# A change to a kernel

A Trainium2 kernel in Tile for eight cores. Each change is traced through the code before it is run; then its result is given, and at the end why.

## The inputs

From the reference program:

~~~python
kernel_name = 'mk_hybrid_d1_jaxref_r8_ef69be'
~~~

The reference program's inputs, by name, type and shape, before any split over the cores:

~~~text
L0_attn_a_hidden_states: bfloat16 [2, 1024, 256]
L0_attn_a_Wq: bfloat16 [256, 256]
L0_attn_a_bq: bfloat16 [256]
L0_attn_a_Wk: bfloat16 [256, 256]
L0_attn_a_bk: bfloat16 [256]
L0_attn_a_Wv: bfloat16 [256, 256]
L0_attn_a_bv: bfloat16 [256]
L0_attn_a_Wo: bfloat16 [256, 256]
L0_attn_a_bo: bfloat16 [256]
L0_attn_b_wq: bfloat16 [256, 256]
L0_attn_b_wk: bfloat16 [256, 64]
L0_attn_b_wv: bfloat16 [256, 64]
L0_attn_b_wo: bfloat16 [256, 256]
L0_ffn_w_gate: bfloat16 [256, 1024]
L0_ffn_w_up: bfloat16 [256, 1024]
L0_ffn_w_down: bfloat16 [1024, 256]
~~~

## The kernel

This version passes the check below.

~~~python
from contextlib import ExitStack, nullcontext
import ml_dtypes
import numpy as np
from concourse import bass, mybir
from concourse.libnrt import (
    PhysicalAddress,
    get_dma_mask_from_physical,
    logical_to_physical_core_id,
)
F32 = mybir.dt.float32
BF16 = mybir.dt.bfloat16
F16 = mybir.dt.float16
I32 = mybir.dt.int32
AF = mybir.ActivationFunctionType
OP = mybir.AluOpType
ENG = mybir.EngineType
P = 128
D = 256
H = 32
HD = 8
EPS = 1e-5
SCALE = 1.0 / float(np.sqrt(8.0))
GROUPS = [list(range(8))]
KVW = 208
def input_shard_spec():
    return {"L0_attn_a_hidden_states": ("core_a", None, None)}
def _peer(arm, rank):
    base = arm.logical - arm.logical % 8
    me = int(arm) % 128
    ph = logical_to_physical_core_id(base + rank, arm.node_id_4, trn_type="TRN2") % 128
    return PhysicalAddress.from_phys(ph), get_dma_mask_from_physical(me, ph)
def _split_engines(masks):
    n = 16 // len(masks)
    taken, out = 0, []
    for m in masks:
        free = [e for e in range(16) if (m & ~taken) >> e & 1][:n]
        assert len(free) == n
        s = sum(1 << e for e in free)
        taken |= s
        out.append(s)
    return out, n
def kernel(tc, ins, outs):
    nc = tc.nc
    V, A, G, T, S = nc.vector, nc.scalar, nc.gpsimd, nc.tensor, nc.sync
    x_in = ins["L0_attn_a_hidden_states"]
    out = outs[0]
    bf = ml_dtypes.bfloat16
    j = np.arange(P)[:, None]
    i = np.arange(P)[None, :]
    eye = np.eye(P, dtype=np.float32)
    negd0 = np.where(j < i, -1e10, 0.0).astype(np.float32)
    keep0 = (j >= i).astype(np.float32)
    keep1 = (j < i).astype(np.float32)
    c_tab = nc.inline_tensor(np.concatenate([eye, negd0, keep0, keep1], axis=1).astype(bf), name="ctab")
    c_eyeh = nc.inline_tensor(eye.astype(np.float16), name="eyeh")
    keepw = np.stack([keep1 if (k % 4) > 0 else np.ones_like(keep1) for k in range(8)]).astype(bf)
    c_keepw = nc.inline_tensor(keepw, name="keepw")
    blk = (np.arange(P)[:, None] // HD == np.arange(16)[None, :]).astype(bf)
    c_blk = nc.inline_tensor(blk, name="blk")
    jrow = np.tile(np.repeat(3 - np.arange(4), 64), 2).reshape(1, 512)
    c_j = nc.inline_tensor(np.ascontiguousarray(np.broadcast_to(jrow, (P, 512)).astype(np.int32)), name="jtab")
    with ExitStack() as es:
        cp = es.enter_context(tc.sbuf_pool(name="const", bufs=1))
        wp = es.enter_context(tc.sbuf_pool(name="work", bufs=2))
        pp = es.enter_context(tc.sbuf_pool(name="probs", bufs=4))
        ps_s = es.enter_context(tc.psum_pool(name="ps_s", bufs=2))
        ps_m = es.enter_context(tc.psum_pool(name="ps_m", bufs=2))
        ps_pv = es.enter_context(tc.psum_pool(name="ps_pv", bufs=2))
        pid = S.partition_id()
        xt = cp.tile([P, 8, D], BF16, name="xt")
        xrows = x_in[0]
        def load_x(s):
            base = ((pid + s) % 4) * 256
            S.dma_start(
                out=xt[:, 2 * s : 2 * s + 2, :],
                in_=xrows[bass.ds(base, 256), :].rearrange("(t p) f -> p t f", p=P),
            )
        def load_w(eng, name, cols):
            t = cp.tile([P, 2, cols], BF16, name="w_" + name)
            eng.dma_start(out=t[:], in_=ins[name].rearrange("(k p) c -> p k c", p=P))
            return t
        def load_col(eng, name):
            t = cp.tile([P, 2], BF16, name="c_" + name)
            with nc.allow_non_contiguous_dma(reason="bias columns"):
                eng.dma_start(out=t[:], in_=ins[name].rearrange("(k p) -> p k", p=P))
            return t
        def load_row(eng, name):
            t = cp.tile([P, D], BF16, name="r_" + name)
            eng.dma_start(out=t[:], in_=ins[name][:].partition_broadcast(P))
            return t
        blkm = cp.tile([P, 16], BF16, name="blkm")
        A.dma_start(out=blkm[:], in_=c_blk[:, :])
        wq = load_w(A, "L0_attn_a_Wq", D)
        load_x(0)
        identh_t = cp.tile([P, P], F16, name="identh")
        S.dma_start(out=identh_t[:], in_=c_eyeh[:, :])
        identh = identh_t[:]
        wk = load_w(S, "L0_attn_a_Wk", D)
        bqc = load_col(S, "L0_attn_a_bq")
        bkc = load_col(S, "L0_attn_a_bk")
        wv = load_w(S, "L0_attn_a_Wv", D)
        bvb = load_row(S, "L0_attn_a_bv")
        load_x(1)
        load_x(2)
        load_x(3)
        xh = cp.tile([64, 4, D], BF16, name="xh")
        S.dma_start(out=xh[:], in_=xrows[bass.ds((pid % 4) * 256, 256), :].rearrange("(a p) f -> p a f", p=64))
        bob = load_row(S, "L0_attn_a_bo")
        wg = load_w(S, "L0_ffn_w_gate", 1024)
        wu = load_w(S, "L0_ffn_w_up", 1024)
        wd = cp.tile([P, 2, 4, D], BF16, name="wd")
        S.dma_start(out=wd[:], in_=ins["L0_ffn_w_down"].rearrange("(g p j) c -> p g j c", g=2, p=P))
        jt = cp.tile([P, 512], I32, name="jt")
        S.dma_start(out=jt[:], in_=c_j[:, :])
        wqb0 = load_w(S, "L0_attn_b_wq", D)
        wkb0 = load_w(S, "L0_attn_b_wk", 64)
        wvb = load_w(S, "L0_attn_b_wv", 64)
        ct = cp.tile([P, 4, P], BF16, name="ct")
        S.dma_start(out=ct[:], in_=c_tab[:, :].rearrange("p (a f) -> p a f", a=4))
        ident, nd0, kp0, kp1 = (ct[:, a, :] for a in range(4))
        kpw_t = cp.tile([P, P], BF16, name="kpw_t")
        S.dma_start(out=kpw_t[:], in_=c_keepw[bass.ds(pid, 1), :, :].rearrange("o p f -> (o p) f"))
        woh = cp.tile([P, 2, D], BF16, name="woh")
        wobh = cp.tile([P, 2, D], BF16, name="wobh")
        woa_v = ins["L0_attn_a_Wo"].rearrange("(k i d) n -> i k d n", i=2, d=8)
        wob_v = ins["L0_attn_b_wo"].rearrange("(v c i d) n -> c i v d n", v=8, c=2, i=2)
        for i2 in range(2):
            for c2 in range(2):
                S.dma_start(out=woh[c2 * 64 : c2 * 64 + 64, i2, :], in_=woa_v[i2, c2 * 8 : c2 * 8 + 8])
                S.dma_start(out=wobh[c2 * 64 : c2 * 64 + 64, i2, :], in_=wob_v[c2, i2])
        mhalf = cp.tile([P, 1], F32, name="mhalf")
        G.memset(mhalf[:], -0.5)
        epst = cp.tile([P, 1], F32, name="epst")
        V.memset(epst[:], EPS)
        warm = cp.tile([P, 1], F32, name="warm")
        A.activation(warm[:], epst[:], AF.Sqrt)
        msk = cp.tile([P, 16, 64], BF16, name="msk")
        V.tensor_copy(msk[:], blkm[:].unsqueeze(2).to_broadcast([P, 16, 64]))
        def evac_T(src, n=P, dst=None, tag="xnT"):
            pst = ps_m.tile([P, 2, P], F16, name="ps_t", tag="m")
            for c in range(2):
                T.transpose(pst[:, c, :], src[:, c * P : (c + 1) * P], identh)
            if dst is None:
                dst = wp.tile([P, 2, n], F16, name="xT", tag=tag + str(n))[:]
            V.tensor_copy(dst, pst[:, :, 0:n])
            return dst
        xn_pad = [cp.tile([P, D], F16, name="xn_pad%d" % k) for k in range(3)]
        cT_pad = [cp.tile([P, 192], F16, name="cT_pad%d" % k) for k in range(2)]
        hb_pad = [cp.tile([P, 9 * 64], BF16, name="hb_pad%d" % k) for k in range(2)]
        turn = {"xn": 0, "cT": 0, "hb": 0}
        def padded(kind, tiles):
            turn[kind] += 1
            return tiles[turn[kind] % len(tiles)]
        def stats(xa, n):
            st = wp.tile([n, 6], F32, name="st", tag="st")
            V.bn_stats(st[:], xa)
            mv = wp.tile([n, 2], F32, name="mv", tag="mv")
            V.bn_aggr(mv[:], st[:])
            return mv
        def rstd_pool(mv, n):
            ve = wp.tile([n, 1], F32, name="ve", tag="ve")
            V.tensor_scalar(ve[:], mv[:, 1:2], EPS, None, OP.add)
            r = wp.tile([n, 1], F32, name="r", tag="r")
            G.tensor_tensor(r[:], ve[:], mhalf[0:n, :], OP.pow)
            return r
        def rstd_act(mv, n):
            sd = wp.tile([n, 1], F32, name="sd", tag="sd")
            A.activation(sd[:], mv[:, 1:2], AF.Sqrt, bias=epst[:])
            r = wp.tile([n, 1], F32, name="ra", tag="ra")
            V.reciprocal(r[:], sd[:])
            return r
        def normed(xa, mv, r, n):
            xn = wp.tile([P, D], F16, name="xn", tag="xn") if n == P else padded("xn", xn_pad)
            V.tensor_scalar(xn[0:n], xa, mv[:, 0:1], r[:], OP.subtract, OP.mult)
            return xn[:]
        KT = [cp.tile([P, 8, P], BF16, name="KT%d" % c) for c in range(2)]
        VA = cp.tile([P, 8, H, 9], BF16, name="VA")
        QB = [[cp.tile([P, 16, P], BF16, name="QB%d%d" % (h, c)) for c in range(2)] for h in range(2)]
        xbo = cp.tile([64, 4, D], F32, name="xbo")
        def expand_q(dst, q, tok):
            V.tensor_tensor(dst[:, :, tok], q[:, tok].unsqueeze(1).to_broadcast([P, 16, 64]), msk[:], OP.mult)
        HALF = (slice(0, 64), slice(64, P))
        def proj_q(t, xnT, c, eng):
            psq = ps_m.tile([P, P], F32, name="psq", tag="m")
            for kt in range(2):
                T.matmul(psq[:], wq[:, kt, c * P : (c + 1) * P], xnT[:, kt, :], start=kt == 0, stop=kt == 1)
            qs = wp.tile([P, P], BF16, name="qs", tag="qs")
            if eng is A:
                A.activation(qs[:], psq[:], AF.Identity, bias=bqf[:, c : c + 1])
            else:
                V.tensor_scalar(qs[:], psq[:], bqf[:, c : c + 1], None, OP.add)
            return qs
        def proj_k(t, xnT, cs):
            psk = ps_m.tile([P, 2, P], F32, name="psk", tag="m")
            for c in cs:
                for kt in range(2):
                    T.matmul(psk[:, c, :], wk[:, kt, c * P : (c + 1) * P], xnT[:, kt, :],
                             start=kt == 0, stop=kt == 1)
                V.tensor_scalar(KT[c][:, t, :], psk[:, c, :], bkf[:, c : c + 1], None, OP.add)
        def proj_v(t, xnT):
            psv = ps_m.tile([P, D], F32, name="psv", tag="m")
            for kt in range(2):
                T.matmul(psv[:], xnT[:, kt, :], wv[:, kt, :], start=kt == 0, stop=kt == 1)
            V.tensor_tensor(VA[:, t, :, 0:8], psv[:].rearrange("p (h d) -> p h d", d=8),
                            bvb[:].rearrange("p (h d) -> p h d", d=8), OP.add)
        bqf = cp.tile([P, 2], F32, name="bqf")
        bkf = cp.tile([P, 2], F32, name="bkf")
        def scores(u):
            sp = ps_s.tile([P, 1024], F32, name="sp", tag="s")
            neg = u["neg"]
            for b in range(2):
                q = u["q"](b)
                dst = sp[:, b * 512 : b * 512 + 512]
                if len(q.shape) == 3:
                    qdst = dst.rearrange("p (h t) -> p h t", h=q.shape[1])
                else:
                    qdst = dst.rearrange("p (v h t) -> p v h t", v=q.shape[1], h=q.shape[2])
                T.matmul(qdst, u["kt"], q, start=True, stop=neg is None)
                if neg is not None:
                    T.matmul(dst.rearrange("p (h t) -> p h t", t=64), ident,
                             neg.unsqueeze(1).to_broadcast([P, 8, 64]), start=False, stop=True)
            u["pr"] = pp.tile([P, 1024], BF16, name="pr", tag="p")
            A.activation(u["pr"][:], sp[:], AF.Exp, scale=SCALE)
            if u["keep"] is not None:
                pr3 = u["pr"][:].rearrange("p (h t) -> p h t", t=64)
                V.tensor_tensor(pr3, pr3, u["keep"].unsqueeze(1).to_broadcast([P, 16, 64]), OP.mult)
        def weigh(u):
            for k in range(8):
                T.matmul(u["out"](k), u["pr"][:, k * P : (k + 1) * P], u["v"](k),
                         start=u["first"] and k == 0, stop=u["last"], skip_group_check=True)
        pending = []
        chains = []
        def advance():
            room = 520
            for ch in list(chains):
                if ch not in chains:
                    continue
                for _ in range(2 if ch["urgent"] else 1):
                    if ch["cost"] is not None and ch["cost"] <= room:
                        room -= ch["cost"]
                        ch["cost"] = next(ch["gen"], None)
                if ch["cost"] is None:
                    chains.remove(ch)
        def finish(*names):
            for ch in list(chains) if names else chains[::-1]:
                if not names or ch["name"] in names:
                    for _ in ch["gen"]:
                        pass
                    chains.remove(ch)
        def push(u, lag=2):
            if u is not None:
                scores(u)
                pending.append(u)
            while len(pending) > (lag if u is not None else 0):
                w = pending.pop(0)
                weigh(w)
                if w["after"] is not None:
                    name, gen, urgent = w["after"]()
                    chains.append(dict(name=name, gen=gen, urgent=urgent, cost=0))
            if u is not None:
                advance()
            else:
                finish()
        def attn_out(parts, w, xres):
            rl = wp.tile([P, 16], F32, name="rlh", tag="rlh")
            cx = wp.tile([P, 16, 8], F16, name="cxh", tag="cxh")
            for sl, pv in parts:
                V.reciprocal(rl[sl, :], pv[:, :, 8])
            for sl, pv in parts:
                V.tensor_tensor(cx[sl], pv[:, :, 0:8], rl[sl, :].unsqueeze(2).to_broadcast([pv.shape[0], 16, 8]), OP.mult)
            yield 70
            pst = ps_m.tile([P, P], F16, name="ps_c", tag="m")
            T.transpose(pst[:], cx[:].rearrange("p h d -> p (h d)"), identh)
            cT = padded("cT", cT_pad)
            V.tensor_copy(cT[:, 0:P], pst[:])
            yield 260
            pso = ps_m.tile([P, D], F32, name="pso", tag="m")
            for i2 in range(2):
                T.matmul(pso[:], cT[:, i2 * 64 : i2 * 64 + P], w[:, i2, :], start=i2 == 0, stop=i2 == 1)
            x1 = wp.tile([64, D], F32, name="x1", tag="x1", bufs=4)
            V.tensor_tensor(x1[:], pso[0:64], xres, OP.add)
            return x1
        def ln_T(x1, dst=None):
            mv = stats(x1, 64)
            r = rstd_pool(mv, 64)
            xn = normed(x1, mv, r, 64)
            yield 0
            yield 0
            yield 130
            return evac_T(xn, 64, dst)
        wg4 = wg[:].rearrange("p k (g q j) -> p k g j q", g=2, j=4)
        wu4 = wu[:].rearrange("p k (g q j) -> p k g j q", g=2, j=4)
        def ffn(x1, dst, silu=False):
            hT = yield from ln_T(x1)
            pg = ps_m.tile([P, 2, 4, 64], F32, name="pg", tag="m")
            pu = ps_m.tile([P, 2, 4, 64], F32, name="pu", tag="m")
            fl = lambda t: t[:].rearrange("p g j q -> p (g j q)")
            new = lambda name, dt=F32: wp.tile([P, 2, 4, 64], dt, name=name, tag=name)
            ga = new("ga")
            for dst_ps, w4 in ((pg, wg4), (pu, wu4)):
                for g in range(2):
                    yield 260
                    for jj in range(4):
                        for kt in range(2):
                            T.matmul(dst_ps[:, g, jj, :], w4[:, kt, g, jj, :], hT[:, kt, :],
                                     start=kt == 0, stop=kt == 1)
                if dst_ps is pg:
                    if silu:
                        A.activation(fl(ga), fl(pg), AF.Silu)
                    else:
                        th = new("th")
                        A.activation(fl(th), fl(pg), AF.Tanh, scale=0.5)
                        V.scalar_tensor_tensor(fl(ga), fl(th), 1.0, fl(pg), OP.add, OP.mult)
            hh = new("hh")
            V.tensor_tensor(fl(hh), fl(ga), fl(pu), OP.mult)
            ke = new("ke", I32)
            V.scalar_tensor_tensor(fl(ke), fl(hh).bitcast(I32), 0x7FFFFFFC, jt[:], OP.bitwise_and, OP.bitwise_or)
            kf = ke[:].bitcast(F32)
            mx = wp.tile([P, 2, 2, 64], F32, name="mx", tag="mx")
            V.tensor_tensor(mx[:], kf[:, :, 0:2, :], kf[:, :, 2:4, :], OP.max)
            mn = wp.tile([P, 2, 2, 64], F32, name="mn", tag="mn")
            V.tensor_tensor(mn[:], kf[:, :, 0:2, :], kf[:, :, 2:4, :], OP.min)
            lo = wp.tile([P, 3, 2, 64], F32, name="lo", tag="lo")
            V.tensor_tensor(lo[:, 0], mx[:, :, 0, :], mx[:, :, 1, :], OP.min)
            V.tensor_tensor(lo[:, 1], mn[:, :, 0, :], mn[:, :, 1, :], OP.max)
            V.tensor_tensor(lo[:, 2], lo[:, 0], lo[:, 1], OP.max)
            mk = new("mk")
            V.tensor_tensor(mk[:], kf, lo[:, 2].unsqueeze(2).to_broadcast([P, 2, 4, 64]), OP.is_ge)
            hb = padded("hb", hb_pad)
            V.tensor_tensor(hb[:, 0:512], fl(hh), fl(mk), OP.mult)
            for _ in range(5):
                yield 0
            pd = ps_m.tile([P, D], F32, name="pd", tag="m")
            for m in range(8):
                if m % 2 == 0:
                    yield 260
                T.matmul(pd[:], hb[:, m * 64 : m * 64 + P], wd[:, m // 4, m % 4, :], start=m == 0, stop=m == 7)
            if silu:
                V.tensor_tensor(dst, pd[0:64], x1, OP.add)
            else:
                V.scalar_tensor_tensor(dst, pd[0:64], 0.5, x1, OP.mult, OP.add)
        mv0 = stats(xt[:, 0, :], P)
        r0 = rstd_act(mv0, P)
        xT0 = evac_T(normed(xt[:, 0, :], mv0, r0, P), P)
        mv1 = stats(xt[:, 1, :], P)
        r1 = rstd_act(mv1, P)
        V.tensor_copy(bqf[:], bqc[:])
        V.tensor_copy(bkf[:], bkc[:])
        for c in range(2):
            qs0 = proj_q(0, xT0, c, A)
            proj_k(0, xT0, (c,))
            expand_q(QB[0][c], qs0, HALF[0])
            expand_q(QB[0][c], qs0, HALF[1])
        V.memset(VA[:, 0, :, 8:9], 1.0)
        proj_v(0, xT0)
        V.memset(VA[:, 1:8, :, 8:9], 1.0)
        tile_T = {}
        def prep(t):
            mv, r = (mv1, r1) if t == 1 else (None, None)
            if mv is None:
                mv = stats(xt[:, t, :], P)
                r = rstd_pool(mv, P)
            xT = evac_T(normed(xt[:, t, :], mv, r, P), P, tag="xnT1" if t == 1 else "xnT")
            tile_T[t] = xT
            proj_k(t, xT, (0, 1))
            proj_v(t, xT)
        prep(1)
        wqb = cp.tile([P, 2, 2, P], BF16, name="wqb")
        wkb = cp.tile([P, 2, P], BF16, name="wkb")
        kv_own = [cp.tile([P, KVW], BF16, name="kv_own%d" % h) for h in range(2)]
        kv_in = [cp.tile([P, 3, KVW], BF16, name="kv_in%d" % h) for h in range(2)]
        x2 = cp.tile([64, 4, D], F32, name="x2")
        XT2 = [cp.tile([P, 2, P], F16, name="XT2_%d" % h) for h in range(2)]
        QB2 = [[cp.tile([P, 16, P], BF16, name="QC%d%d" % (h, c)) for c in range(2)] for h in range(2)]
        gath = [cp.tile([64, 8, D], BF16, name="gath%d" % k) for k in range(4)]
        def prep_rest():
            for k in range(4):
                G.tensor_tensor(xbo[:, k, :], xh[:, k, :], bob[0:64, :], OP.add)
            for kt in range(2):
                for t in range(2):
                    G.tensor_copy(
                        wqb[:, kt, t, :].rearrange("p (i v d) -> p i v d", i=2, d=8),
                        wqb0[:, kt, :].rearrange("p (v t i d) -> p t i v d", t=2, i=2, d=8)[:, t],
                    )
            for u in range(2):
                G.tensor_copy(wkb[:, :, u * 64 : u * 64 + 64], wkb0[:])
            for h in range(2):
                G.memset(kv_own[h][:], 1.0)
            for k in range(3):
                G.memset(xn_pad[k][64:P, :], 0.0)
            for k in range(2):
                G.memset(cT_pad[k][:, P:], 0.0)
                G.memset(hb_pad[k][:, 512:], 0.0)
            for gt in gath:
                G.memset(gt[:], 0.0)
        def exchange_kv(h):
            with tc.collective(replica_groups=GROUPS, shared_outs=[kv_in[h][:]], sems=1, alternate_barrier_sems=True) as cc:
                for arm in tc.SwitchCoreId([ENG.Pool], n=128):
                    me = arm.logical % 8
                    b, r = me // 4, me % 4
                    peers = [(s, _peer(arm, b * 4 + (r - s) % 4)) for s in (1, 2, 3)]
                    masks, n = _split_engines([m for _, (_, m) in peers])
                    cc.remote_dma_fused([
                        bass.RemoteDMATransfer(
                            dma_engine_mask=mk, srcs=[kv_own[h][:]],
                            dsts=[bass.Dst(kv_in[h][:, s - 1, :], rid=pa.rid, pnc=pa.pnc, write_sem=cc.sems[0].sem)],
                            alu_op=bass.HOSTGEN_ALU_COPY,
                        )
                        for (s, (pa, _)), mk in zip(peers, masks)
                    ])
                cc.wait_inc(cc.sems[0], 3 * n, acquire=[kv_in[h][:]])
        def send_out(h, src):
            with tc.collective(replica_groups=GROUPS, shared_outs=[gath[h][:]], sems=1, alternate_barrier_sems=True) as cc:
                for arm in tc.SwitchCoreId([ENG.Pool], n=128):
                    me = arm.logical % 8
                    pa, mask = _peer(arm, 0)
                    cc.remote_dma_fused([
                        bass.RemoteDMATransfer(
                            dma_engine_mask=mask, srcs=[src],
                            dsts=[bass.Dst(gath[h][:, me, :], rid=pa.rid, pnc=pa.pnc, write_sem=cc.sems[0].sem)],
                            alu_op=bass.HOSTGEN_ALU_COPY,
                        )
                    ])
                    if me == 0:
                        base = arm.logical - me
                        n = 0
                        for rr in range(8):
                            phs = logical_to_physical_core_id(base + rr, arm.node_id_4, trn_type="TRN2") % 128
                            n += bin(get_dma_mask_from_physical(phs, int(arm) % 128)).count("1")
                        cc.wait_inc(cc.sems[0], n, acquire=[gath[h][:]])
            ov = out[:, :, :].flatten().rearrange("(k p f) -> p k f", k=8, p=256)
            S.dma_start(out=ov[h * 64 : h * 64 + 64], in_=gath[h][:])
        def kv_b(h):
            xT = XT2[h]
            ps = ps_m.tile([P, 512], F32, name="pskv", tag="m")
            for kt in range(2):
                T.matmul(ps[:, 0:P], wkb[:, kt, :], xT[:, kt, :], start=kt == 0, stop=kt == 1)
            for kt in range(2):
                T.matmul(ps[:, P : P + 64], xT[:, kt, :], wvb[:, kt, :], start=kt == 0, stop=kt == 1)
            V.tensor_copy(kv_own[h][:, 0:P], ps[:, 0:P])
            V.tensor_copy(kv_own[h][:, P : P + 72].rearrange("p (v e) -> p v e", e=9)[:, :, 0:8],
                          ps[:, P : P + 64].rearrange("p (v d) -> p v d", d=8))
            exchange_kv(h)
        def q_b(k):
            h, tok = k // 2, HALF[k % 2]
            psq = ps_m.tile([P, 2, 64], F32, name="psq2", tag="m")
            for c in range(2):
                for kt in range(2):
                    T.matmul(psq[:, c, :], wqb[:, kt, c, :], XT2[h][:, kt, tok], start=kt == 0, stop=kt == 1)
            qs = wp.tile([P, 2, 64], BF16, name="qs2", tag="qs2")
            V.tensor_copy(qs[:], psq[:])
            for c in range(2):
                V.tensor_tensor(QB2[h][c][:, :, tok], qs[:, c, :].unsqueeze(1).to_broadcast([P, 16, 64]), msk[:], OP.mult)
        def units_a(k, t, pv):
            h, tok = k // 2, HALF[k % 2]
            for c in range(2):
                yield dict(
                    q=lambda b, c=c: QB[h][c][:, b * 8 : b * 8 + 8, tok],
                    kt=KT[c][:, t, :],
                    v=lambda j, c=c: VA[:, t, c * 16 + 2 * j : c * 16 + 2 * j + 2, :].rearrange("p h e -> p (h e)"),
                    out=lambda j, c=c: pv[:, c * 8 + j, :],
                    first=t == 0 and c == 0, last=t == 7, neg=None, keep=None,
                    after=(lambda: (("a", k), after_a(k, pv), k == 3)) if t == 7 and c == 1 else None,
                )
        def after_a(k, pv):
            h, tok = k // 2, HALF[k % 2]
            x1 = yield from attn_out([(HALF[0], pv[0:64, :, 0:9]), (HALF[1], pv[64:P, :, 9:18])], woh, xbo[:, k, :])
            yield from ffn(x1[:], x2[:, k, :])
            yield from ln_T(x2[:, k, :], XT2[h][:, :, tok])
            if k % 2 == 1:
                yield 200
                finish(("a", k - 1))
                kv_b(h)
            yield 130
            q_b(k)
        def new_pv():
            return ps_pv.tile([P, 16, 18], F32, name="pv", tag="pv")
        pva = [new_pv(), new_pv()]
        for t in range(4):
            prep(t + 2)
            for k in range(2):
                for u in units_a(k, t, pva[k]):
                    push(u)
        prep(6)
        prep(7)
        prep_rest()
        for k in range(2):
            if k == 1:
                for c in range(2):
                    qs1 = proj_q(1, tile_T[1], c, V)
                    expand_q(QB[1][c], qs1, HALF[0])
                    expand_q(QB[1][c], qs1, HALF[1])
            for t in range(4, 8):
                for u in units_a(k, t, pva[k]):
                    push(u)
        for k in range(2, 4):
            pv = new_pv()
            for t in range(8):
                for u in units_a(k, t, pv):
                    push(u)
        pvb = [ps_pv.tile([P, 2, 16, 9], F32, name="pvb%d" % h, tag="pv") for h in range(2)]
        def units_b(k, kh, slot, first, last):
            h, tok = k // 2, HALF[k % 2]
            src = kv_own[kh][:] if slot == 0 else kv_in[kh][:, slot - 1, :]
            va = src[:, P : P + 72].rearrange("p (v e) -> p v e", e=9)
            keep = None
            if slot == 0 and kh <= h:
                keep = (kp0 if kh == h else kp1)[:, tok]
            elif slot == 3 and h == 0 and kh == 1:
                keep = kpw_t[:, tok]
            neg = None
            if k == 0 and kh == 0 and slot == 0:
                neg, keep = nd0[:, tok], None
            for c in range(2):
                qv = QB2[h][c][:].rearrange("p (i v) t -> p v i t", i=2)
                yield dict(
                    q=lambda b, qv=qv: qv[:, b * 4 : b * 4 + 4, :, tok],
                    kt=src[:, 0:P], v=lambda j: va[:, j, :],
                    out=lambda j, c=c: pvb[h][:, k % 2, c * 8 + j, :],
                    first=first and c == 0, last=last, neg=neg, keep=keep,
                    after=(lambda: (("b", k), after_b(k), k == 2)) if last and c == 1 else None,
                )
        def after_b(k):
            x3 = yield from attn_out([(slice(0, P), pvb[k // 2][:, k % 2])], wobh, x2[:, k, :])
            ob = wp.tile([64, D], BF16, name="ob", tag="ob")
            yield from ffn(x3[:], ob[:], silu=k == 3)
            send_out(k, ob[:])
        started = set()
        for k, kh in ((0, 0), (1, 0), (2, 0), (0, 1), (1, 1), (2, 1), (3, 0), (3, 1)):
            for n, slot in enumerate((1, 2, 3, 0) if kh == 0 else (0, 1, 2, 3)):
                finish(("a", k), ("a", 0), ("a", 1))
                if kh == 1:
                    finish(("a", 2), ("a", 3))
                for u in units_b(k, kh, slot, k // 2 not in started, kh == 1 and n == 3):
                    push(u)
                started.add(k // 2)
        push(None)
~~~

## The check

Each version is built for the chip and then run in the instruction-level simulator with its race detector on. The run must end, and the outputs must be finite and agree with the reference within bounds. A version can fail by a data race, a semaphore race, a deadlock, NaN or inf, wrong values, a read of memory that it has not written, or a refusal by the build. The simulator fills memory that was never written with NaN and refuses most reads of bytes that still belong to an earlier tile. Tile gives a tile its slot at its first write; tiles of one tag take their slots in the order in which the code first writes them, while other ready work may be reordered; a deadlock over slots is found when the kernel is built.

## Change 1, to the kernel above

~~~diff
--- before.py
+++ after.py
@@ -231,22 +231,28 @@
         pending = []
         chains = []
         def advance():
-            room = 520
+            room = 420
             for ch in list(chains):
                 if ch not in chains:
                     continue
-                for _ in range(2 if ch["urgent"] else 1):
-                    if ch["cost"] is not None and ch["cost"] <= room:
-                        room -= ch["cost"]
-                        ch["cost"] = next(ch["gen"], None)
-                if ch["cost"] is None:
-                    chains.remove(ch)
+                ch["wait"] -= 1
+                if ch["wait"] <= 0 and (ch["cost"] <= room or ch["urgent"]):
+                    room -= ch["cost"]
+                    step = next(ch["gen"], None)
+                    if step is None:
+                        chains.remove(ch)
+                    else:
+                        ch["wait"], ch["cost"] = step
         def finish(*names):
-            for ch in list(chains) if names else chains[::-1]:
-                if not names or ch["name"] in names:
-                    for _ in ch["gen"]:
-                        pass
-                    chains.remove(ch)
+            while any(not names or ch["name"] in names for ch in chains):
+                for ch in chains[::-1]:
+                    if ch in chains and next(ch["gen"], None) is None:
+                        chains.remove(ch)
+        lock = [None]
+        def hold(me):
+            while lock[0] is not None and lock[0] is not me:
+                yield 1, 0
+            lock[0] = me
         def push(u, lag=2):
             if u is not None:
                 scores(u)
@@ -256,7 +262,7 @@
                 weigh(w)
                 if w["after"] is not None:
                     name, gen, urgent = w["after"]()
-                    chains.append(dict(name=name, gen=gen, urgent=urgent, cost=0))
+                    chains.append(dict(name=name, gen=gen(urgent), urgent=urgent, cost=0, wait=0))
             if u is not None:
                 advance()
             else:
@@ -268,12 +274,12 @@
                 V.reciprocal(rl[sl, :], pv[:, :, 8])
             for sl, pv in parts:
                 V.tensor_tensor(cx[sl], pv[:, :, 0:8], rl[sl, :].unsqueeze(2).to_broadcast([pv.shape[0], 16, 8]), OP.mult)
-            yield 70
+            yield 2, 70
             pst = ps_m.tile([P, P], F16, name="ps_c", tag="m")
             T.transpose(pst[:], cx[:].rearrange("p h d -> p (h d)"), identh)
             cT = padded("cT", cT_pad)
             V.tensor_copy(cT[:, 0:P], pst[:])
-            yield 260
+            yield 1, 260
             pso = ps_m.tile([P, D], F32, name="pso", tag="m")
             for i2 in range(2):
                 T.matmul(pso[:], cT[:, i2 * 64 : i2 * 64 + P], w[:, i2, :], start=i2 == 0, stop=i2 == 1)
@@ -284,14 +290,13 @@
             mv = stats(x1, 64)
             r = rstd_pool(mv, 64)
             xn = normed(x1, mv, r, 64)
-            yield 0
-            yield 0
-            yield 130
+            yield 4, 130
             return evac_T(xn, 64, dst)
         wg4 = wg[:].rearrange("p k (g q j) -> p k g j q", g=2, j=4)
         wu4 = wu[:].rearrange("p k (g q j) -> p k g j q", g=2, j=4)
-        def ffn(x1, dst, silu=False):
+        def ffn(x1, dst, silu=False, urgent=False):
             hT = yield from ln_T(x1)
+            yield from hold(hT)
             pg = ps_m.tile([P, 2, 4, 64], F32, name="pg", tag="m")
             pu = ps_m.tile([P, 2, 4, 64], F32, name="pu", tag="m")
             fl = lambda t: t[:].rearrange("p g j q -> p (g j q)")
@@ -299,7 +304,8 @@
             ga = new("ga")
             for dst_ps, w4 in ((pg, wg4), (pu, wu4)):
                 for g in range(2):
-                    yield 260
+                    if not urgent or (dst_ps is pg and g == 0):
+                        yield 1, 260
                     for jj in range(4):
                         for kt in range(2):
                             T.matmul(dst_ps[:, g, jj, :], w4[:, kt, g, jj, :], hT[:, kt, :],
@@ -311,6 +317,7 @@
                         th = new("th")
                         A.activation(fl(th), fl(pg), AF.Tanh, scale=0.5)
                         V.scalar_tensor_tensor(fl(ga), fl(th), 1.0, fl(pg), OP.add, OP.mult)
+            lock[0] = None
             hh = new("hh")
             V.tensor_tensor(fl(hh), fl(ga), fl(pu), OP.mult)
             ke = new("ke", I32)
@@ -328,13 +335,14 @@
             V.tensor_tensor(mk[:], kf, lo[:, 2].unsqueeze(2).to_broadcast([P, 2, 4, 64]), OP.is_ge)
             hb = padded("hb", hb_pad)
             V.tensor_tensor(hb[:, 0:512], fl(hh), fl(mk), OP.mult)
-            for _ in range(5):
-                yield 0
+            yield 6, 0
+            yield from hold(hT)
             pd = ps_m.tile([P, D], F32, name="pd", tag="m")
             for m in range(8):
-                if m % 2 == 0:
-                    yield 260
+                if m % 2 == 0 and m > 0 and not urgent:
+                    yield 1, 260
                 T.matmul(pd[:], hb[:, m * 64 : m * 64 + P], wd[:, m // 4, m % 4, :], start=m == 0, stop=m == 7)
+            lock[0] = None
             if silu:
                 V.tensor_tensor(dst, pd[0:64], x1, OP.add)
             else:
@@ -460,18 +468,18 @@
                     v=lambda j, c=c: VA[:, t, c * 16 + 2 * j : c * 16 + 2 * j + 2, :].rearrange("p h e -> p (h e)"),
                     out=lambda j, c=c: pv[:, c * 8 + j, :],
                     first=t == 0 and c == 0, last=t == 7, neg=None, keep=None,
-                    after=(lambda: (("a", k), after_a(k, pv), k == 3)) if t == 7 and c == 1 else None,
+                    after=(lambda: (("a", k), lambda urgent: after_a(k, pv, urgent), k == 3)) if t == 7 and c == 1 else None,
                 )
-        def after_a(k, pv):
+        def after_a(k, pv, urgent):
             h, tok = k // 2, HALF[k % 2]
             x1 = yield from attn_out([(HALF[0], pv[0:64, :, 0:9]), (HALF[1], pv[64:P, :, 9:18])], woh, xbo[:, k, :])
-            yield from ffn(x1[:], x2[:, k, :])
+            yield from ffn(x1[:], x2[:, k, :], urgent=urgent)
             yield from ln_T(x2[:, k, :], XT2[h][:, :, tok])
             if k % 2 == 1:
-                yield 200
+                yield 1, 200
                 finish(("a", k - 1))
                 kv_b(h)
-            yield 130
+            yield 1, 130
             q_b(k)
         def new_pv():
             return ps_pv.tile([P, 16, 18], F32, name="pv", tag="pv")
@@ -484,6 +492,7 @@
         prep(6)
         prep(7)
         prep_rest()
+        es.enter_context(tc.manual_schedule(engines={ENG.PE, ENG.Activation}))
         for k in range(2):
             if k == 1:
                 for c in range(2):
@@ -518,12 +527,12 @@
                     kt=src[:, 0:P], v=lambda j: va[:, j, :],
                     out=lambda j, c=c: pvb[h][:, k % 2, c * 8 + j, :],
                     first=first and c == 0, last=last, neg=neg, keep=keep,
-                    after=(lambda: (("b", k), after_b(k), k == 2)) if last and c == 1 else None,
+                    after=(lambda: (("b", k), lambda urgent: after_b(k, urgent), k == 2)) if last and c == 1 else None,
                 )
-        def after_b(k):
+        def after_b(k, urgent):
             x3 = yield from attn_out([(slice(0, P), pvb[k // 2][:, k % 2])], wobh, x2[:, k, :])
             ob = wp.tile([64, D], BF16, name="ob", tag="ob")
-            yield from ffn(x3[:], ob[:], silu=k == 3)
+            yield from ffn(x3[:], ob[:], silu=k == 3, urgent=urgent)
             send_out(k, ob[:])
         started = set()
         for k, kh in ((0, 0), (1, 0), (2, 0), (0, 1), (1, 1), (2, 1), (3, 0), (3, 1)):
~~~

### Trace

1. The diff in order.
   - `advance` gets `room = 420`, a per-chain `wait`, and an urgent bypass.
   - `finish` becomes a round robin over `chains[::-1]`; `lock` and `hold` are new.
   - `push` builds `gen(urgent)` with `wait=0`.
   - `attn_out`, `ln_T` and `ffn` yield pairs. `ffn` takes the lock around `pg`/`pu` and around `pd` (PSUM tag "m", two slots), and skips yields when urgent.
   - `after_a`, `after_b` and the `after` lambdas carry `urgent`.
   - `tc.manual_schedule(engines={ENG.PE, ENG.Activation})` is entered after `prep_rest()`.
   - No buffer, shape, operand, tag or semaphore is new.

2. Protocol of the generators. Every remaining `yield` in the chains' generators gives a pair: `2, 70`, `1, 260`, `4, 130`, `6, 0`, `1, 200`, `1, 130`, and `1, 0` in `hold`. `ch["wait"], ch["cost"] = step` always unpacks, and `next(..., None) is None` means exhausted only. The lambdas bind `k` and `pv` of their own generator call, so no late binding occurs.

3. Could `finish` re-enter a running generator? `after_a(1)` calls `finish(("a", k - 1))`; if ("a",0) were still listed, the loop would call `next` on ("a",1) itself, which Python refuses. The times decide. Let S be the push that appends chain 0. Without contention a chain does attention output at 1, `ps_c` at 3, `pso` at 4, the `hT` evacuation at 8, `pg` and `pu` at 9 to 12, `pd` at 18 to 21, the last evacuation at 25, then `kv_b` (odd k) and `q_b`.

4. Chain 1 starts at S+8, takes the lock at S+16, and releases it at S+20. Chain 0 reaches `hold` at S+18, yields `1, 0`, takes the lock at S+21, does `pd` at 21 to 24, evacuates at 28 and ends at 29. Chain 1 does `pd` at 26 to 29, evacuates at 33 and reaches `finish` at 34, when chain 0 is already gone. The inner `any` is false, so no re-entry occurs.

5. The other pair is chain 2 with urgent chain 3. Chain 2 starts at S+24. Its `pso` is delayed at 28 and 29, because 130 + 260 leaves 30, so it runs at 30. Its `hT` comes at 34, `hb` at 38, `pd` at 44 to 47, evacuation at 51, end at 52. Chain 3 starts at S+40: `pso` at 44 by the bypass, `hT` at 48, all of `pg` and `pu` at 49, `pd` at 55, evacuation at 59, `kv_b` at 60. Chain 2 is gone by eight pushes.

6. Reads of b data. The b units begin about S+38. Unit (0, 0) needs `q_b(0)` (29) and `kv_b(0)` (34). Unit (1, 0) at 46 needs `q_b(1)` (35). Unit (2, 0) at 54 needs chain 2 (52). Unit (0, 1) at 62 needs `kv_own[1]` (60). Were any late, the `finish` calls drive it first, since they loop until the named chains leave.

7. Can the lock spin for ever? `hold` returns once `lock[0]` is None. The holder is always a listed chain, and both `advance` and `finish` step it. In `finish` all chains move, not only the named ones, so a holder outside the names also progresses. `lock[0] = None` follows both the `pu` loop and the `pd` loop. The same `hT` object serves as `me` both times, and no path leaves `ffn` while holding. This closes.

8. PSUM slots under fixed PE order. An open tile across a yield is `pg`, `pu` or `pd`. `pg` is evacuated by Tanh and `scalar_tensor_tensor`, or by Silu where `silu` is set, before `pu` is first written, so under the lock at most one "m" tile is unfinished across any yield. Every other user (`ps_c`, `pso`, `ps_t`, `psq2`, `pskv`, `psq`) is written and copied out between two yields, so it cycles through the second slot. Hence no later PE instruction is needed to free a slot for an earlier one. Without the lock two open tiles could block a third, and that is the case it excludes.

9. Banks and bits. `pg` and `pu` are 2·4·64·4 = 2048 bytes, one bank each. Their eight groups per tile run one after another, each closed before the next opens, as the Trainium skill's PSUM page requires where `first_mm` clears a whole bank. `pd` is one group in its own bank. The interleaved work sits in other tiles, hence other banks. The "pv" slots: `pvb[0]` is first written near S+40, and chain 2's attention output read `pv` at 25; `pvb[1]` near 56, with chain 3's read at 41.

10. The padded tiles rotate by hand, so program order matters. `hb_pad` has two. The a-chains write at 12, 20, 38 and 49; their `pd` reads end at 24, 29, 47 and 55. The third write reuses the first buffer after 24, the fourth the second after 29.

11. The b chains are tighter. b0 is appended at 72, with `hb` at 84. b1 starts at 80; its `pso` is pushed to 85, and it takes the lock at 89. b0 waits from 90 to 94, and its `pd` ends at 97. b1 writes `hb` at 93 into the other buffer. b2 starts at 88, evacuates at 96, obtains the lock at 97 after b0, and writes b0's buffer at 98. That is after b0's last read, because b2 could not run past `hold` earlier. b1's `pd` is at 99 to 102. b3 is appended in `push(None)` and writes b1's buffer after b1 has ended. `cT_pad` lives from `ps_c` to `pso` and has two, and `xn_pad` has three; neither overlaps itself.

12. Work tags. `xnT64` (two slots): at most two chains hold an unread `hT`, for example b1 until 93 and then b2 from 96. `x1` has four slots for at most three live. `ga` is live only under the lock. `cxh` lives two steps, and chains start at least eight apart except b3, by which time earlier uses have ended.

13. ACT order. Exp of unit u+2 precedes Tanh emitted by the following `advance`. Tanh waits for `pg` matmuls, which precede later scores on PE. Program order is a topological order of both queues, so pinning it adds no cycle as long as the slots come free in that order, as counted in step 8. Collective order stays `kv_b(0)`, `kv_b(1)`, then `send_out` 0 to 3, alike on every core. The internals of `manual_schedule` are not printed; it leaves the `ExitStack` before the pools.

14. Forecast: no step meets a fault. The riskiest new access is the open `pg`/`pu`/`pd` tile across yields with PE order pinned; `yield from hold(hT)` closes it. The second is `finish` inside a running generator, closed by the counts of steps 4 and 5. The version should pass, with the remaining doubt on the builder's handling of pinned order.

Verdict before the run: it passes the check (chance of passing: 80 in 100).

### Result

The version passed the check.

## Why change 1 passed

A near version deadlocked:

~~~text
concourse.bass_interp.DeadlockException: Deadlock detected!
Tile ps_c_2846 (needed by I-2847, InstMatmult from kernel.py::275) is waiting for a slot of tag 'm' of pool 'ps_m' (bufs=2); all of that tag's slots are held by pd_2820, pg_2800.
If the tiles on a line above must be live at the same time, raise bufs= for their tag or give some of them another tag.
Core 0, ins I-2848, InstTensorCopy from kernel.py::277 deadlocked waiting for instruction I-2847, InstMatmult from kernel.py::275 to complete in instruction I-2848
Core 0, ins I-2850, InstMatmult from kernel.py::218 deadlocked waiting for instruction I-2847, InstMatmult from kernel.py::275 to start in instruction I-2850
[cut]
~~~

From that version to this one:

~~~diff
--- before.py
+++ after.py
@@ -245,9 +245,13 @@
                         ch["wait"], ch["cost"] = step
         def finish(*names):
-            for ch in list(chains) if names else chains[::-1]:
-                if not names or ch["name"] in names:
-                    for _ in ch["gen"]:
-                        pass
-                    chains.remove(ch)
+            while any(not names or ch["name"] in names for ch in chains):
+                for ch in chains[::-1]:
+                    if ch in chains and next(ch["gen"], None) is None:
+                        chains.remove(ch)
+        lock = [None]
+        def hold(me):
+            while lock[0] is not None and lock[0] is not me:
+                yield 1, 0
+            lock[0] = me
         def push(u, lag=2):
             if u is not None:
@@ -293,4 +297,5 @@
         def ffn(x1, dst, silu=False, urgent=False):
             hT = yield from ln_T(x1)
+            yield from hold(hT)
             pg = ps_m.tile([P, 2, 4, 64], F32, name="pg", tag="m")
             pu = ps_m.tile([P, 2, 4, 64], F32, name="pu", tag="m")
@@ -313,4 +318,5 @@
                         A.activation(fl(th), fl(pg), AF.Tanh, scale=0.5)
                         V.scalar_tensor_tensor(fl(ga), fl(th), 1.0, fl(pg), OP.add, OP.mult)
+            lock[0] = None
             hh = new("hh")
             V.tensor_tensor(fl(hh), fl(ga), fl(pu), OP.mult)
@@ -331,4 +337,5 @@
             V.tensor_tensor(hb[:, 0:512], fl(hh), fl(mk), OP.mult)
             yield 6, 0
+            yield from hold(hT)
             pd = ps_m.tile([P, D], F32, name="pd", tag="m")
             for m in range(8):
@@ -336,4 +343,5 @@
                     yield 1, 260
                 T.matmul(pd[:], hb[:, m * 64 : m * 64 + P], wd[:, m // 4, m % 4, :], start=m == 0, stop=m == 7)
+            lock[0] = None
             if silu:
                 V.tensor_tensor(dst, pd[0:64], x1, OP.add)
~~~

Tag `m` of `ps_m` has two slots, and `es.enter_context(tc.manual_schedule(engines={ENG.PE, ENG.Activation}))` keeps PE in written order. A `pg`, `pu` or `pd` tile left unfinished at a `yield` needs later PE matmuls before its slot can come free. Two such tiles plus a third first write therefore block each other.

The budget makes this concrete, with S the push that appends chain 0. Without the lock, ("b",0) writes its first `pd` matmuls at S+89 and ("b",1) its first half of `pg`. At S+90, ("b",0) spends 260 of 420, so the other half of `pg` (260) does not fit in 160. The `ps_c` transpose of ("b",2) (70) is then written. Both slots are open and PE stands at that transpose. The near run's message names these tiles: `ps_c_2846` waits while `pd_2820, pg_2800` hold the slots. That the three belong to b chains is likely; the message does not name chains.

In this version `yield from hold(hT)` stands before both tiles. ("b",1) holds the lock from S+88, ("b",0) waits, and `lock[0] = None` comes after the last `pu` or `pd` matmul. One open tile at most crosses a yield, leaving one slot for the short users. The round-robin `finish` keeps a lock holder moving; the old drain would spin on a waiting chain. The rule is in the code and the message.

On a chip. No chip run of this version is shown, and a pass in the simulator leaves that open.

The trace in hindsight. Step 8 decided it, with step 7 for the lock's release; the near run confirms "two open tiles could block a third".

False in numbers, not in conclusion. Step 3, "attention output at 1": `push` appends and then calls `advance()`, so it is S+0. Step 3 thus runs one push late throughout (`hT` S+7, `pd` S+17 to S+20). So do `hold` at S+18 in step 4 (S+17), chain 3 after its start in step 5 (`pso` S+43, `kv_b` S+59, so chain 2 is gone by seven pushes), the `pv` reads at 25 and 41 in step 9, the 12, 49 and 55 in step 10, the example in step 12, and the b chains after their starts in step 11. The other numbers of steps 4, 5 and 10 hold, because the budget holds chain 1's `pso` back one push and chain 2's three. Step 5's "by the bypass" is also false: chain 2 is still waiting at S+43, so 260 fits in 420. In step 11 ("b",1) locks at S+88, ("b",0) waits S+89 to S+92 and ends `pd` at S+96. Step 6, "(1, 0) at 46", "at 54", "at 62": 47, 55 and 63; the b units begin at S+39, and `kv_own[1]` is written at S+59, not 60. Margins survive each correction.

Step 13 rested on `manual_schedule`, whose internals are not printed; the pass settles that doubt for the simulator.

To carry over. When PE order is pinned and generators interleave tiles of one PSUM tag, count the tiles left unfinished at each yield against `bufs`, and walk the budget to see which third tile is written next. Where a lock limits that count, check that every drain loop also steps the holder.
